# Graph attention layer followed by a routed mixture-of-experts feed-forward

A Trainium2 kernel in raw Bass, and a series of changes to it. Each change is traced through the code, then its result is given.

The kernel works on strips of 128 rows; a first loop, `groups`, takes eight strips at a time. The sync engine loads the rows into `x_sb`, Vector normalises each strip into one of two `xn` buffers, the tensor engine transposes it and multiplies it by `w_aug`, and Vector copies the result into table rows that Pool stores to `table`. Pool also adds every normalised strip into `xn_sum`, from which the tensor engine later forms column sums in `psL` and Vector the mean `xmean`. That first loop also begins the search of the adjacency; later loops go on with it, gather table rows, form the attention output, scatter rows to expert regions and run the experts in blocks. Each engine has its own stream, and counted semaphores such as `v_xn`, `pe_xT`, `pl_sum` and `xg_in` order every exchange between them.

## The inputs

The reference program's inputs, by name, type and shape:

~~~text
x: float32 [8192, 256]
adj: int32 [8192, 8192]
L0_gnn_W: float32 [256, 256]
L0_gnn_a: float32 [512, 1]
L0_ffn_router_w: float32 [32, 256]
L0_ffn_router_b: float32 [32]
L0_ffn_W1: float32 [32, 256, 64]
L0_ffn_b1: float32 [32, 64]
L0_ffn_W2: float32 [32, 64, 256]
L0_ffn_b2: float32 [32, 256]
~~~

## The kernel

This version passes the check below. Parts that the changes do not touch are left out, as marked.

~~~python
import concourse.bass as bass
from concourse import mybir
from collections import namedtuple
from contextlib import ExitStack
P = 128
D = 256
DH = D // P
E = 32
H = 64
ROW = 260
Q = 4
TOP = 8
K = 16
KD = 5
KT = K - KD
GATHERS = KD + 1
RING = 12
STORES = 3
TAIL = 3
FOLD = 8
GROUP = 8
EPS = 1e-5
ALPHA = 0.2
MASK_VAL = -9000000000000000.0
NO_TOKEN = 1.0e6
Does = namedtuple("Does", "ahead search decode attend fetch prepare post place")
def gat_moe(nc, x, adj, gW, ga, rw, rb, W1, b1, W2, b2, out, table, region):
    f32, i32, u32 = mybir.dt.float32, mybir.dt.int32, mybir.dt.uint32
    bf16, f8 = mybir.dt.bfloat16, mybir.dt.float8e4
    ALU, ACT, AX = mybir.AluOpType, mybir.ActivationFunctionType, mybir.AxisListType
    N = x.shape[0]
    NS = N // P
    NG = NS // GROUP
    LAG = NG // 2
    C = N // Q
    WORDS = C // FOLD
    CAND = K * FOLD
    UNIT = 4096
    NONE_WORD = 2.75 - 2 ** FOLD
    SPAN = N + 2 * P
    BLOCKS = NS + E - 1
    NULL_ROW = E // 2 * SPAN
    assert RING % STORES == 0 and RING % 2 == 0 and TAIL % STORES == 0 and 2 * GROUP >= GROUP + GATHERS and BLOCKS // RING <= E and LAG % 2 == 0 and NS % (2 * GROUP) == 0 and NS >= LAG + 4 and 3 * RING <= BLOCKS <= P
    ctx = ExitStack()
    with ctx:
        def sb(name, shape, dt=f32):
            return ctx.enter_context(nc.sbuf_tensor(name, shape, dt))
        def ps(name, shape, dt=f32):
            return ctx.enter_context(nc.psum_tensor(name, shape, dt))
        def sem(name):
            return ctx.enter_context(nc.semaphore(name))
        ident = sb("ident", [P, P])
        ones_f = sb("ones_f", [P, P])
        ones_b = sb("ones_b", [P, P], bf16)
        before = sb("before", [P, P], bf16)
# ... lines 56 to 72 left out
        part_no = sb("part_no", [P, 1])
        pad_row = sb("pad_row", [P, ROW])
        w_aug = sb("w_aug", [P, DH, D + 2])
        w_raw = sb("w_raw", [P, DH, D])
        w_t = sb("w_t", [P, DH, D])
        a_sb = sb("a_sb", [P, DH, 2])
        rw_sb = sb("rw_sb", [E, D])
        rw_t = sb("rw_t", [P, DH, E])
        rb_sb = sb("rb_sb", [P, E])
        x_sb = sb("x_sb", [P, NS, D])
        x_flat = x_sb[:, :, :].rearrange("p s d -> p (s d)")
        w2_sb = x_flat[:, 0:E * D].rearrange("p (e n) -> p e n", e=E)
        w1_sb = x_flat[:, E * D:E * D + E * (DH * H + 1)].rearrange("p (e n) -> p e n", e=E)
        W_STRIP = (E * D + E * (DH * H + 1)) // D
        st = sb("st", [P, GROUP, 6])
        mv = sb("mv", [P, GROUP, 2])
        ve = sb("ve", [P, GROUP])
        rs = sb("rs", [P, GROUP])
        xn = [sb(f"xn{i}", [P, D]) for i in range(2)]
        xT = [sb(f"xT{i}", [P, DH, P]) for i in range(2)]
        xn_sum = sb("xn_sum", [P, D])
        xmean = sb("xmean", [P, DH])
        mean_sb = sb("mean_sb", [1, ROW])
        s1 = sb("s1", [P, NS])
        s2 = sb("s2", [P, NS])
        raw_all = sb("raw_all", [P, Q * C], i32)
        raw = [raw_all[:, q * C:(q + 1) * C] for q in range(Q)]
        sg = [sb(f"sg{i}", [P, Q, C], f8) for i in range(2)]
        top_word = sb("top_word", [P, Q, TOP])
        rest_word = sb("rest_word", [P, Q * TOP])
        word16 = sb("word16", [P, K])
        word_i = sb("word_i", [P, K], i32)
        bits = sb("bits", [P, K, FOLD + 1], i32)
        code = sb("code", [P, CAND])
        key = sb("key", [P, CAND])
        key2 = sb("key2", [P, CAND])
        key16 = sb("key16", [P, K])
        keys = sb("keys", [P, NS, K])
        tails = sb("tails", [P, NS], bf16)
        tail_sign = [sb(f"tail_sign{i}", [P, KT]) for i in range(2)]
        tail_row = [sb(f"tail_row{i}", [P, KT + 3]) for i in range(2)]
# ... lines 114 to 126 left out
        G = [G_all[:, i * GROUP:i * GROUP + GATHERS, :] for i in range(2)]
# ... lines 128 to 183 left out
        psO = [ps(f"psO{i}", [P, 512]) for i in range(2)]
        psT = ps("psT", [P, 512])
        psL = ps("psL", [P, 512])
        psC = psL
        psXn = [psT, psO[0]]
        psX = [psF[0], psW[0]]
        psH = [psL, psW[1]]
        const_in = sem("const_in")
        ffn_in = sem("ffn_in")
        consts = sem("consts")
        v_const = sem("v_const")
        pe_w = sem("pe_w")
        v_w = sem("v_w")
        xg_in = [sem(f"xg_in{i}") for i in range(2)]
        v_st = sem("v_st")
        v_var = sem("v_var")
        pl_rs = sem("pl_rs")
        v_xn = sem("v_xn")
        pe_xT = sem("pe_xT")
        pe_sum = sem("pe_sum")
        pl_sum = sem("pl_sum")
        a_xT = sem("a_xT")
        pe_wh = sem("pe_wh")
        v_wh = sem("v_wh")
        v_s = sem("v_s")
        tab_out = [sem(f"tab_out{i}") for i in range(2)]
        mean_out = sem("mean_out")
        raw_in = [sem(f"raw_in{q}") for q in range(Q)]
        a_sg = sem("a_sg")
        v_top = sem("v_top")
        pe_fold = sem("pe_fold")
        v_fold_w = sem("v_fold_w")
        v_dec = sem("v_dec")
        v_idx = sem("v_idx")
        a_tail = sem("a_tail")
        pe_ends = sem("pe_ends")
        v_ends = sem("v_ends")
        v_to_slot = sem("v_to_slot")
        pe_slot = sem("pe_slot")
        v_slot = sem("v_slot")
        v_slot_s = sem("v_slot_s")
# ... lines 225 to 264 left out
        VP = 8
        VE = 9
        VD = 12
        VS = 5
        VT = 4
        def groups(eng, step):
            for g in range(NG):
                step(g, g % 2, g // 2, g > 0, g + 1 < NG)
        def does(u):
            return Does(ahead=u + LAG + 1 < NS, search=u + LAG < NS, decode=u + LAG - 1 < NS, attend=u < NS, fetch=u + 1 < NS, prepare=u + 2 < NS,
                        post=1 <= u < NS + 1, place=2 <= u < NS + 2)
        def rounds(eng, step):
            def peeled(u0, u1):
                for u in range(u0, u1):
                    step(u, u % 2, does(u))
# ... lines 280 to 287 left out
        def dense_strips(eng, step):
            with eng.Fori(0, NS // 2) as i:
                for par in range(2):
                    step(i * 2 + par, par)
        DV_A = 7
        DV_STRIP = NS * DV_A + 2 + NS * 2 + 1
        PLAN_ROWS = 24
        PLAN_STEPS = PLAN_ROWS + 7
        TURNS = BLOCKS // RING
        def blocks_loop(eng, stages):
            def step(i, r, turn):
                for stage, lag in stages:
                    if not isinstance(i, int) or 0 <= i - lag < BLOCKS:
                        stage(i - lag, (r - lag) % RING, turn if lag <= r else turn - 1)
            eng.wait_ge(v_plan, PLAN_STEPS)
            eng.nop(nofuse=True)
            steps = eng.value_load(steps_i[0:1, 0:1], min_val=1, max_val=BLOCKS + TAIL)
            for r in range(RING):
                step(r, r, 0)
            with eng.Fori(1, TURNS) as turn:
                with eng.If(steps > turn * RING):
                    for r in range(RING):
                        step(turn * RING + r, r, turn)
            with eng.If(steps > TURNS * RING):
                for i in range(TURNS * RING, BLOCKS + TAIL):
                    step(i, i % RING, i // RING)
            return steps
        block = ctx.enter_context(nc.Block())
        @block.sync
        def _(sp):
            sp.dma_start(w_raw[:, :, :], gW.rearrange("(h p) n -> p h n", p=P)).then_inc(const_in, 16)
            def load_group(g, par, i):
                sp.wait_ge(v_xn, g * GROUP + GROUP)
                sp.nop(nofuse=True)
                sp.dma_start(x_sb[:, bass.ds(g * GROUP, GROUP), :],
                             x[bass.ds(g * GROUP * P, GROUP * P), :].rearrange("(r p) d -> p r d", p=P)
                             ).then_inc(xg_in[par], 16)
            def load_strip(t, quarters=range(Q)):
                for q in quarters:
                    sp.wait_ge(a_sg, t * Q + q + 1)
                    sp.nop(nofuse=True)
                    sp.dma_start(raw[q], adj[bass.ds(t * P, P), q * C:(q + 1) * C]).then_inc(raw_in[q], 16)
            def group(g, par, i, behind, ahead):
                load_group(g, par, i)
                load_strip(i, range(2 * par, 2 * par + 2))
            groups(sp, group)
            load_strip(LAG)
            def load_weights(part):
                if part == 0:
                    sp.wait_ge(v_post, W_STRIP * VP + 2 * VP + 3)
                    sp.nop(nofuse=True)
                    sp.dma_start(w2_sb[H:H + 1, :, :], b2.rearrange("(o e) n -> o e n", o=1)).then_inc(ffn_in, 16)
                    with nc.allow_non_contiguous_dma(reason="a small matrix, transposed"):
                        sp.dma_start(w1_sb[0:H, :, DH * H], b1.rearrange("e n -> n e")).then_inc(ffn_in, 16)
# ... lines 342 to 347 left out
            def load_pads(part):
                for e in range(part * E // LAG, (part + 1) * E // LAG):
                    at = e // 2 * SPAN + e % 2 * (SPAN - P)
                    sp.dma_start(region[at:at + P, :], pad_row[:, :]).then_inc(pad_out, 16)
            def step(u, par, do):
                if do.ahead:
                    load_strip(u + LAG + 1)
                if isinstance(u, int) and NS - LAG <= u < NS:
                    load_weights(u - NS + LAG)
                    load_pads(u - NS + LAG)
# ... lines 358 to 400 left out
        def _(pool):
            pool.memset(ones_f[:, :], 1.0).then_inc(consts, 1)
            pool.memset(ones_b[:, :], 1.0).then_inc(consts, 1)
            pool.memset(ident[:, :], 0.0).then_inc(consts, 1)
            pool.memset(minus_half[:, :], -0.5).then_inc(consts, 1)
            pool.wait_ge(consts, 4)
            pool.nop(nofuse=True)
            pool.affine_select(out=ident[:, :], in_=ident[:, :], compare_op=ALU.not_equal, fill=1.0, base=0,
                               pattern=[[-1, P]], channel_multiplier=1).then_inc(consts, 1)
            pool.affine_select(out=before[:, :], in_=ones_b[:, :], compare_op=ALU.is_gt, fill=0.0, base=0,
# ... lines 411 to 429 left out
                pool.iota(tile[:, :], [[by_pair, E // 2], [step_odd, 2]], base=at, channel_multiplier=0,
                          allow_small_or_imprecise_dtypes=True).then_inc(consts, 1)
            pool.iota(token_no[:, :], [[P, NS]], base=0, channel_multiplier=1,
                      allow_small_or_imprecise_dtypes=True).then_inc(consts, 1)
            pool.iota(part_no[:, :], [[0, 1]], base=0, channel_multiplier=1,
                      allow_small_or_imprecise_dtypes=True).then_inc(consts, 1)
            pool.wait_ge(v_const, 11)
            pool.nop(nofuse=True)
            for par in range(2):
                pool.dma_start(table[N:N + 1, par * (ROW // 2):(par + 1) * (ROW // 2)],
                               pad_row[0:1, 0:ROW // 2]).then_inc(tab_out[par], 16)
            def inverse_stds(g):
                pool.wait_ge(v_var, g + 1)
                pool.nop(nofuse=True)
                pool.tensor_tensor(rs[:, :], ve[:, :], minus_half[:, :], ALU.pow).then_inc(pl_rs, 1)
            inverse_stds(0)
            pool.dma_start(region[NULL_ROW:NULL_ROW + P, :], pad_row[:, :]).then_inc(null_out, 16)
            last_row = pool.to_reg(N - 1)
            mean_row = pool.to_reg(N)
            last_region_row = pool.to_reg(NULL_ROW - 1)
            def row_sum(s, r):
                pool.wait_ge(v_xn, s + 1 + 2 * GROUP)
                if s:
                    pool.wait_ge(pl_sum, s)
                pool.nop(nofuse=True)
                pool.tensor_tensor(xn_sum[:, :], xn_sum[:, :], xn[r % 2][:, :], ALU.add).then_inc(pl_sum, 1)
            def group(g, par, i, behind, ahead):
                for r in range(GROUP):
                    row_sum(g * GROUP + r, r)
                if ahead:
                    inverse_stds(g + 1)
                pool.wait_ge(v_wh, g * GROUP + GROUP + 2)
                pool.nop(nofuse=True)
                pool.dma_start(table[bass.ds(g * GROUP * P, GROUP * P), :].rearrange("(r p) d -> p r d", p=P),
                               table_rows_sb[par][:, :, :]).then_inc(tab_out[par], 16)
            groups(pool, group)
            pool.wait_ge(v_wh, NS + 2 + 1)
            pool.nop(nofuse=True)
            pool.dma_start(table[N:N + 1, :], mean_sb[:, :]).then_inc(mean_out, 16)
            pool.wait_ge(v_s, NG)
            pool.nop(nofuse=True)
            pool.wait_ge(tab_out[0], 16 + 8 * NG)
            pool.nop(nofuse=True)
            pool.wait_ge(tab_out[1], 16 + 8 * NG)
            pool.nop(nofuse=True)
            pool.wait_ge(mean_out, 16)
            pool.nop(nofuse=True)
            def gather(par, k0, k1, done):
                for k in range(k0, k1):
                    pool.indirect_dma_start(
                        out=G[par][:, k, :], out_offset=None, in_=table[:, :],
                        in_offset=bass.IndirectOffsetOnAxis(ap=idx[par][:, k:k + 1], axis=0),
                        bounds_check=mean_row if k == 0 else last_row, oob_is_err=False).then_inc(done[par], 16)
            def gather_waits(u, par):
                pool.wait_ge(v_idx, u + 1)
# ... lines 485 to 487 left out
            def inverse_std(w, par):
                pool.wait_ge(v_post, w * VP + 2 * VP + 6)
                pool.nop(nofuse=True)
                pool.tensor_tensor(x1[par][:, D + 1:D + 2], ve2[:, :], minus_half[:, 0:1], ALU.pow).then_inc(pl_rs2, 1)
            def scatter(w, par):
                pool.wait_ge(v_place, w * VE + VE + VE)
                pool.nop(nofuse=True)
                pool.indirect_dma_start(
                    out=region[:, :], out_offset=bass.IndirectOffsetOnAxis(ap=posu[par][:, 0:1], axis=0),
                    in_=x1[par][:, :], in_offset=None, bounds_check=last_region_row, oob_is_err=False
                ).then_inc(sc_out[par], 16)
            def gather_tail(u, par):
                pool.wait_ge(v_tail_idx, u + 1)
                pool.nop(nofuse=True)
                gather(par, KD, GATHERS, gat)
# ... lines 503 to 519 left out
                def dense(t, par):
                    inverse_std(t + NS, par)
                    scatter(t + NS, par)
                dense_strips(pool, dense)
            def store_block(b, r, turn):
                pool.wait_ge(v_y, b + 1 + RING)
                pool.nop(nofuse=True)
                pool.indirect_dma_start(
                    out=out[:, :], out_offset=bass.IndirectOffsetOnAxis(ap=tok[r % STORES][:, 0:1], axis=0),
                    in_=yb[r % STORES][:, :], in_offset=None, bounds_check=last_row, oob_is_err=False
                ).then_inc(y_out[r % STORES], 16)
            steps = blocks_loop(pool, [(store_block, TAIL)])
# ... lines 532 to 541 left out
        def _(act):
# ... lines 543 to 557 left out
            def signs(t, par, q):
# ... lines 559 to 561 left out
                act.activation(sg[par][:, q, :], raw[q], ACT.Sign, bias=minus_half[:, 0:1],
                               saturate=False).then_inc(a_sg, 1)
            def group(g, par, i, behind, ahead):
                for r in range(GROUP):
                    transposes(g * GROUP + r, r)
                    if r % 4 == 2:
                        signs(i, i % 2, 2 * par + r // 4)
            groups(act, group)
            def attention_sum(w, par):
                act.wait_ge(pe_o, w + 3)
                act.wait_ge(v_post, w * VP + 2 * VP)
                act.activation(hh[:, :], psO[par][:, 0:D], ACT.Copy, scale=rden[par][:, 0:1]).then_inc(a_h, 1)
            def elu_exp(w):
                act.wait_ge(v_post, w * VP + 2 * VP + 1)
                act.activation(ex[:, :], um[:, :], ACT.Exp).then_inc(a_ex, 1)
            def transposes2(w):
                act.wait_ge(pe_t2, w + 1)
                act.wait_ge(pe_lg, w + 1)
                act.activation(xT2[:, :, :].rearrange("p h n -> p (h n)"), psT[:, 0:D], ACT.Copy).then_inc(a_x2, 1)
            def softmax_exp(u):
                act.wait_ge(v_sm, u * VS + VS)
                act.activation(pr[:, :], ee[:, :], ACT.Exp, bias=nmx[:, 0:1], accum_out=den[:, 0:1]).then_inc(a_p, 1)
# ... lines 584 to 627 left out
            def copy_xT(b, r, turn):
                act.wait_ge(pe_xb, b + 1)
                act.activation(xTb[r % 2][:, :, :].rearrange("p h n -> p (h n)"), psX[r % 2][:, 0:D],
                               ACT.Copy).then_inc(a_xb, 1)
# ... lines 632 to 644 left out
            blocks_loop(act, [(copy_xT, 1), (hidden, 2), (copy_w1, 0)])
        @block.vector
        def _(v):
            v.sem_inc(v_wh, 2)
            v.sem_inc(v_xn, 2 * GROUP)
            v.sem_inc(v_top, Q)
            v.sem_inc(v_post, 2 * VP)
            v.sem_inc(v_place, VE)
            v.sem_inc(v_y, RING)
            for j in range(FOLD):
                v.memset(fields[:, :, j], 2 * UNIT << j).then_inc(v_const, 1)
            v.memset(fields[:, :, FOLD], 2 * UNIT - 1).then_inc(v_const, 1)
            v.memset(share[:, :], 2.0 / P)
            half = WORDS // 2
            for q in range(Q):
                v.memset(word_no[P // 2:P, q, :], q * C / UNIT)
            v.memset(most_words[:, :], NONE_WORD).then_inc(v_const, 1)
            v.memset(pad_row[:, 0:D + 2], 0.0)
            v.memset(pad_row[:, D + 2:ROW], NO_TOKEN)
            v.memset(pen[:, :], 0.0)
            v.memset(xn_sum[:, :], 0.0)
            for i in range(3):
                v.memset(cum[i][:, :], 0.0)
            v.memset(mean_sb[:, :], 0.0)
            for par in range(2):
                v.memset(x1[par][:, :], 0.0)
                v.memset(w1_b[par][:, :], 0.0)
            v.memset(slot_s[:, :], 0.0).then_inc(v_const, 1)
            v.memset(G_all[:, :, :], 0.0)
            v.wait_ge(consts, 19)
            for par in range(2):
                v.tensor_scalar(hT[par][H:P, :], part_no[H:P, 0:1].to_broadcast([P - H, P]), float(H), None, ALU.is_equal)
            v.tensor_copy(count[:, :], region_base[:, :]).then_inc(v_const, 1)
            for j in range(FOLD):
                v.tensor_scalar(fold_w[:, j, :], ident[:, :], float(1 << j), None, ALU.mult, saturate=False)
            for k in range(2):
                v.tensor_scalar(word_no[0:P // 2, :, k * half:(k + 1) * half],
                                slot_no[0:P // 2, 0:half].unsqueeze(1).to_broadcast([P // 2, Q, half]),
                                float(k * half), 1.0 / UNIT, ALU.add, ALU.mult).then_inc(v_fold_w, 1)
            for h in range(DH):
                v.wait_ge(pe_w, h + 1)
# ... lines 686 to 688 left out
            for h in range(DH):
                v.wait_ge(pe_w, DH + 1)
                v.tensor_copy(w_aug[:, h, D:D + 2], psL[:, 2 * h:2 * h + 2]).then_inc(v_w, 1)
            v.wait_ge(pe_w, DH + 2)
            v.tensor_copy(rw_t[:, :, :], psW[0][:, 0:DH * E].rearrange("p (h e) -> p h e", h=DH)).then_inc(v_w, 1)
            def search(t, q):
                v.wait_ge(pe_fold, t * 2 + q // 2 + 5)
                if q == 0 and (not isinstance(t, int) or t):
                    v.wait_ge(v_dec, t * VD - VD + 5)
                v.nop(nofuse=True)
                v.max(top_word[:, q, :], psF[q // 2][:, q % 2 * WORDS:(q % 2 + 1) * WORDS]).then_inc(v_top, 1)
            def merge_first(t):
                v.wait_ge(v_top, t * Q + 2 * Q)
                v.nop(nofuse=True)
                v.max(word16[:, 0:TOP], top_word[:, :, :].rearrange("p q n -> p (q n)")).then_inc(v_dec, 1)
# ... lines 704 to 708 left out
            def merge_second(t):
                v.wait_ge(v_dec, t * VD + 2)
                v.nop(nofuse=True)
                v.max(word16[:, TOP:K], rest_word[:, :]).then_inc(v_dec, 1)
# ... lines 713 to 749 left out
            def decode_keep(t):
                at = t * VD
                v.wait_ge(v_dec, at + 11)
                v.tensor_copy(keys[:, bass.ds(t, 1), :], key16[:, :].unsqueeze(1)).then_inc(v_dec, 1)
            def x_rows(s):
                return x_sb[:, bass.ds(s, 1), :].rearrange("p o d -> p (o d)")
            def group_stats(g, par, i, r):
                if r == 0:
                    v.wait_ge(xg_in[par], i * 16 + 16)
                    v.nop(nofuse=True)
                v.bn_stats(st[:, r, :], x_rows(g * GROUP + r)).then_inc(v_st, 1)
            def group_variances(g):
                v.wait_ge(v_st, g * 2 * GROUP + GROUP)
                v.nop(nofuse=True)
                for r in range(GROUP):
                    v.bn_aggr(mv[:, r, :], st[:, r, :]).then_inc(v_st, 1)
                v.wait_ge(v_st, g * 2 * GROUP + 2 * GROUP)
                v.tensor_scalar(ve[:, :], mv[:, :, 1], EPS, None, ALU.add).then_inc(v_var, 1)
            def normalise(g, par, r):
                s = g * GROUP + r
                if r == 0:
                    v.wait_ge(pl_rs, g + 1)
                v.wait_ge(pe_xT, s + 1)
                if s >= 2:
                    v.wait_ge(pl_sum, s - 1)
                v.tensor_scalar(xn[r % 2][:, :], x_rows(s), mv[:, r, 0:1], rs[:, r:r + 1],
                                ALU.subtract, ALU.mult).then_inc(v_xn, 1)
            def table_rows(g, par, i, r):
                v.wait_ge(pe_wh, g * GROUP + r + 1 + 2)
                if r == 0:
                    v.wait_ge(tab_out[par], i * 16 + 16)
                v.tensor_copy(table_rows_sb[par][:, r, 0:D + 2], psW[r % 2][:, 0:D + 2]).then_inc(v_wh, 1)
            def prepare(g, par, i, behind, ahead):
                next_i = i if par == 0 else i + 1
                for r in range(GROUP):
                    normalise(g, par, r)
                    if par == 1 and r == 0:
                        search(i, 0)
                        search(i, 1)
                    if behind and par == 0 and r == 0:
                        search(i - 1, 2)
                        search(i - 1, 3)
                        merge_first(i - 1)
                    if behind and par == 0 and r == 1:
                        merge_rest(i - 1)
                        merge_second(i - 1)
                    if behind and par == 0 and r == 2:
                        decode_words(i - 1)
                        decode_bits(i - 1)
                    if behind and par == 0 and r == 3:
                        decode_columns(i - 1)
                        decode_keys(i - 1)
                    if behind and par == 0 and r == 4:
                        decode_first(i - 1)
                        decode_rest(i - 1)
                    if behind and par == 0 and r == 5:
                        decode_second(i - 1)
                        decode_keep(i - 1)
                    if r >= 2:
                        table_rows(g, par, i, r - 2)
                    if ahead and r >= GROUP // 2:
                        for k in range(2):
                            group_stats(g + 1, 1 - par, next_i, (r - GROUP // 2) * 2 + k)
                if ahead:
                    group_variances(g + 1)
                table_rows(g, par, i, GROUP - 2)
                table_rows(g, par, i, GROUP - 1)
                v.wait_ge(v_wh, g * GROUP + GROUP + 2)
                v.tensor_copy(s2[:, bass.ds(g * GROUP, GROUP)], table_rows_sb[par][:, :, D])
                v.tensor_copy(s1[:, bass.ds(g * GROUP, GROUP)], table_rows_sb[par][:, :, D + 1]).then_inc(v_s, 1)
            for r in range(GROUP):
                group_stats(0, 0, 0, r)
            group_variances(0)
            groups(v, prepare)
            search(LAG - 1, 2)
            search(LAG - 1, 3)
            v.wait_ge(pe_sum, 1)
            v.tensor_scalar(xmean[:, :], psL[:, 0:DH], 1.0 / N, None, ALU.mult).then_inc(v_w, 1)
            v.wait_ge(pe_w, DH + 3)
            v.tensor_copy(mean_sb[:, 0:D + 1], psW[0][0:1, 0:D + 1]).then_inc(v_wh, 1)
            v.wait_ge(v_s, NG)
            def indices(u, par):
                v.wait_ge(v_dec, u * VD + VD)
                v.tensor_scalar(idx[par][:, 0:KD], keys[:, bass.ds(u, 1), 0:KD].rearrange("p o k -> p (o k)"), -1.0, float(N),
                                ALU.mult, ALU.add).then_inc(v_idx, 1)
            def slots_of_rows(u, par):
                v.wait_ge(pe_ends, u + 1)
                v.tensor_copy(tail_row[par][:, KT:KT + 2], psW[0][:, D:D + 2]).then_inc(v_ends, 1)
                v.wait_ge(v_ends, 2 * u + 1)
                v.tensor_scalar(begun[:, :], slot_no[:, :], tail_row[par][:, KT:KT + 1], None, ALU.is_ge).then_inc(v_ends, 1)
                v.wait_ge(v_ends, 2 * u + 2)
                if not isinstance(u, int) or u >= 2:
                    v.wait_ge(pe_slot_p, u - 1)
                v.scalar_tensor_tensor(out=to_slot[par][:, :], in0=slot_no[:, :], scalar=tail_row[par][:, KT + 1:KT + 2],
                                       in1=begun[:, :], op0=ALU.is_lt, op1=ALU.mult).then_inc(v_to_slot, 1)
            def rows_of_slots(u, par):
                at = u * VT
# ... lines 847 to 858 left out
            def slot_scores(u, par, i16):
                v.wait_ge(gat[par], i16)
                v.wait_ge(pe_row_s, u)
                v.tensor_scalar(slot_s[:, :], slot_col[par][:, :], G[par][:, KD, D:D + 1], None, ALU.mult).then_inc(v_slot_s, 1)
            def penalties(u):
                v.tensor_scalar(pen[:, 1:K], keys[:, bass.ds(u, 1), 1:K].rearrange("p o k -> p (o k)"), 0.0,
                                MASK_VAL / ALPHA, ALU.is_equal, ALU.mult).then_inc(v_sm, 1)
# ... lines 866 to 878 left out
            def row_weights(u, par):
# ... lines 880 to 882 left out
                v.nop(nofuse=True)
                v.tensor_tensor(diag[:, 0:KD, :], ident[:, :].unsqueeze(1).to_broadcast([P, KD, P]),
                                pr[:, 0:KD].unsqueeze(2).to_broadcast([P, KD, P]), ALU.mult).then_inc(v_diag, 1)
            def slot_weights(u, par):
# ... lines 887 to 891 left out
            def post_min(w):
                v.wait_ge(a_h, w + 3)
                v.tensor_scalar(um[:, :], hh[:, :], 0.0, None, ALU.min).then_inc(v_post, 1)
            def post_elu(w):
                v.wait_ge(a_ex, w + 1)
                v.scalar_tensor_tensor(out=el[:, :], in0=ex[:, :], scalar=-1.0, in1=hh[:, :],
                                       op0=ALU.add, op1=ALU.max).then_inc(v_post, 1)
# ... lines 899 to 903 left out
            def post_stats(w, par):
                v.wait_ge(v_post, w * VP + 2 * VP + 3)
                v.bn_stats(st2[:, :], x1[par][:, 0:D]).then_inc(v_post, 1)
            def post_mean(w, par):
                v.wait_ge(v_post, w * VP + 2 * VP + 4)
                v.nop(nofuse=True)
                v.bn_aggr(x1[par][:, D:D + 2], st2[:, :]).then_inc(v_post, 1)
            def post_variance(w, par, strip):
                v.wait_ge(v_post, w * VP + 2 * VP + 5)
                v.tensor_scalar(ve2[:, :], x1[par][:, D + 1:D + 2], EPS, None, ALU.add).then_inc(v_post, 1)
                v.tensor_copy(x1[par][:, D + 2:D + 3], token_no[:, bass.ds(strip, 1)]).then_inc(v_post, 1)
            def post_norm(w, par):
                v.wait_ge(pl_rs2, w + 1)
                v.tensor_scalar(xn2[:, :], x1[par][:, 0:D], x1[par][:, D:D + 1], x1[par][:, D + 1:D + 2],
                                ALU.subtract, ALU.mult).then_inc(v_post, 1)
            def place_logits(w):
                v.wait_ge(pe_lg, w + 2)
                v.tensor_tensor(lg[:, :], psL[:, 0:E], rb_sb[:, :], ALU.add).then_inc(v_place, 1)
            def place_best(w):
                v.wait_ge(v_place, w * VE + VE + 1)
                v.nop(nofuse=True)
                v.max(lmax[:, :], lg[:, :]).then_inc(v_place, 1)
            def place_argmax(w):
                v.wait_ge(v_place, w * VE + VE + 2)
                v.nop(nofuse=True)
                v.max_index(lidx[:, :], lmax[:, :], lg[:, :]).then_inc(v_place, 1)
            def place_expert(w):
                v.wait_ge(v_place, w * VE + VE + 3)
                v.tensor_copy(ef[:, :], lidx[:, 0:1]).then_inc(v_place, 1)
# ... lines 933 to 981 left out
            def half_up(u, par):
                return (u - par) * 8 + 16
            def half_done(w, par):
                return (w - par) * 8
            def step(u, par, do):
# ... lines 987 to 1013 left out
                if do.post:
                    post_x1(w, 1 - par, x_rows(w), None if isinstance(w, int) and w < 2 else half_done(w, 1 - par))
                if do.attend:
                    slot_weights(u, par)
# ... lines 1018 to 1046 left out
                if do.place:
                    place_ranks(y)
                    place_pick(y)
                    place_position(y, par)
                if isinstance(u, int) and u == NS - 1:
                    flag_parts()
                if isinstance(u, int) and u == NS:
                    flag_sum()
            rounds(v, step)
            v.wait_ge(v_flag, 6)
            flag = v.value_load(flag_i[0:1, 0:1], min_val=0, max_val=4 * P)
            with v.If(flag > 0):
# ... lines 1059 to 1061 left out
                def dense(t, par):
                    A = t * DV_STRIP + 1
                    with v.Fori(0, NS) as b:
                        at = A + b * DV_A
                        v.tensor_scalar(diag[:, 0, :], ident[:, :], s2[:, bass.ds(b, 1)], None, ALU.mult).then_inc(d_v, 1)
                        v.wait_ge(d_in, (t * NS + b) * 16 + 16)
                        v.tensor_scalar(diag[:, 2, :], adj_block[:, :], 0.0, None, ALU.is_gt).then_inc(d_v, 1)
# ... lines 1069 to 1118 left out
            def pick(col, row, of):
                v.wait_ge(v_plan, planned(v.tensor_tensor_reduce(out=le2[:, :], in0=row[:, :], in1=of[:, :], scale=1.0, scalar=0.0,
                                               op0=ALU.mult, op1=ALU.add, accum_out=plan[:, col:col + 1])))
# ... lines 1122 to 1161 left out
        def _(pe):
# ... lines 1163 to 1171 left out
            for fh in range(DH):
# ... lines 1173 to 1175 left out
                for kh in range(DH):
                    mm = pe.transpose(psT[:, kh * P:(kh + 1) * P], w_raw[:, kh, fh * P:(fh + 1) * P], ident[:, :])
                mm.then_inc(pe_w, 1)
            pe.wait_ge(v_w, DH)
            pe.nop(nofuse=True)
            for kh in range(DH):
                for fh in range(DH):
                    mm = pe.matmul(psL[:, 2 * kh:2 * kh + 2], w_t[:, fh, kh * P:(kh + 1) * P], a_sb[:, fh, :],
                                   start=(fh == 0), stop=(fh == DH - 1))
            mm.then_inc(pe_w, 1)
            for h in range(DH):
                mm = pe.transpose(psW[0][:, h * E:(h + 1) * E], rw_sb[:, h * P:(h + 1) * P], ident[0:E, 0:E])
            mm.then_inc(pe_w, 1)
            pe.wait_ge(v_w, 3 * DH)
            def transposes(s, r):
                pe.wait_ge(v_xn, s + 1 + 2 * GROUP)
                pe.wait_ge(a_xT, s + 1)
                pe.nop(nofuse=True)
                for h in range(DH):
                    mm = pe.transpose(psXn[r % 2][:, h * P:(h + 1) * P], xn[r % 2][:, h * P:(h + 1) * P], ident[:, :])
                mm.then_inc(pe_xT, 1)
            def table_rows(s, r):
                pe.wait_ge(a_xT, s + 3)
                pe.wait_ge(v_wh, s + 1)
                pe.nop(nofuse=True)
                for h in range(DH):
                    mm = pe.matmul(psW[r % 2][:, 0:D + 2], xT[r % 2][:, h, :], w_aug[:, h, :],
                                   start=(h == 0), stop=(h == DH - 1))
                mm.then_inc(pe_wh, 1)
            def fold(t, par, h):
                pe.wait_ge(a_sg, t * Q + 2 * h + 2 + Q)
                pe.wait_ge(v_top, t * Q + 2 * h + 2)
                pe.nop(nofuse=True)
                words = psF[h][:, :].rearrange("p (q w) -> p q w", q=2)
                for j in range(FOLD):
                    pe.matmul(words, fold_w[:, j, :], sg[par][:, 2 * h:2 * h + 2, j * WORDS:(j + 1) * WORDS],
                              start=(j == 0), stop=False)
                pe.matmul(words, share[:, :], word_no[:, 2 * h:2 * h + 2, :], start=False, stop=True).then_inc(pe_fold, 1)
            def group(g, par, i, behind, ahead):
                for r in range(GROUP):
                    transposes(g * GROUP + r, r)
                    if r:
                        table_rows(g * GROUP + r - 1, r - 1)
                table_rows(g * GROUP + GROUP - 1, GROUP - 1)
                fold(i, i % 2, par)
            pe.wait_ge(v_fold_w, 2)
            groups(pe, group)
            pe.wait_ge(pl_sum, NS)
            pe.nop(nofuse=True)
            for h in range(DH):
                mm = pe.matmul(psL[:, h:h + 1], xn_sum[:, h * P:(h + 1) * P], ones_f[:, 0:1], start=True, stop=True)
            mm.then_inc(pe_sum, 1)
            pe.wait_ge(v_w, 3 * DH + 2)
            pe.wait_ge(v_wh, NS + 2)
            pe.nop(nofuse=True)
            for h in range(DH):
                mm = pe.matmul(psW[0][0:1, 0:D + 2], xmean[:, h:h + 1], w_aug[:, h, :],
                               start=(h == 0), stop=(h == DH - 1))
            mm.then_inc(pe_w, 1)
            pe.wait_ge(v_wh, NS + 3)
            def tail_ends(u):
                pe.wait_ge(a_tail, 2 * u + 1)
                if not isinstance(u, int) or u:
                    pe.wait_ge(v_slot, u * VT - VT + 1)
                pe.nop(nofuse=True)
                pe.matmul(psW[0][:, D:D + 1], before[:, :], tails[:, bass.ds(u, 1)], start=True, stop=True)
                pe.matmul(psW[0][:, D + 1:D + 2], upto[:, :], tails[:, bass.ds(u, 1)], start=True, stop=True).then_inc(pe_ends, 1)
            def tail_slots(u, par):
                pe.wait_ge(v_to_slot, u + 1)
                pe.wait_ge(a_tail, 2 * u + 2)
                pe.nop(nofuse=True)
                pe.matmul(psW[0][:, 0:KT + 3], to_slot[par][:, :], tail_row[par][:, :], start=True, stop=True
# ... lines 1248 to 1258 left out
            def weighted_sum(u, par):
# ... lines 1260 to 1262 left out
                for k in range(KD):
                    pe.matmul(psO[par][:, 0:D], diag[:, k, :], G[par][:, k, 0:D], start=(k == 0), stop=False)
                pe.wait_ge(v_diag, 3 * u + 3)
                pe.matmul(psO[par][:, 0:D], diag[:, KD, :], G[par][:, KD, 0:D], start=False, stop=True).then_inc(pe_o, 1)
            def post_transposes(w):
                pe.wait_ge(v_post, w * VP + 2 * VP + 8)
                pe.wait_ge(a_x2, w + 1)
                pe.nop(nofuse=True)
                for h in range(DH):
                    mm = pe.transpose(psT[:, h * P:(h + 1) * P], xn2[:, h * P:(h + 1) * P], ident[:, :])
                mm.then_inc(pe_t2, 1)
            def logits(w):
                pe.wait_ge(v_place, w * VE + 7)
                pe.wait_ge(a_x2, w + 2)
                pe.nop(nofuse=True)
                for h in range(DH):
                    mm = pe.matmul(psL[:, 0:E], xT2[:, h, :], rw_t[:, h, :], start=(h == 0), stop=(h == DH - 1))
                mm.then_inc(pe_lg, 1)
            def ranks(w):
                pe.wait_ge(v_place, w * VE + VE + 5)
                pe.matmul(psC[:, 2 * E:3 * E], before[:, :], oh[:, :], start=True, stop=True)
                pe.matmul(psC[:, 3 * E:4 * E], ones_b[:, :], oh[:, :], start=True, stop=True).then_inc(pe_cum, 1)
            def flag_counts():
# ... lines 1286 to 1288 left out
                pe.nop(nofuse=True)
                pe.matmul(psW[0][0:1, 2 * P:2 * P + 1], flagc[:, 0:1], ones_f[:, 0:1], start=True, stop=False)
                pe.matmul(psW[0][0:1, 2 * P:2 * P + 1], flagc[:, 1:2], ones_f[:, 0:1], start=False, stop=True)
                pe.matmul(psW[0][0:1, P:P + NS], ones_b[:, 0:1], tails[:, :], start=True, stop=True).then_inc(pe_flag, 1)
            pe.wait_ge(v_w, 3 * DH + 1)
# ... lines 1294 to 1296 left out
            def step(u, par, do):
# ... lines 1298 to 1314 left out
                if do.post:
                    post_transposes(u - 1)
                if isinstance(u, int) and u == NS:
                    flag_counts()
            rounds(pe, step)
            pe.wait_ge(v_flag, 6)
            flag = pe.value_load(flag_i[0:1, 0:1], min_val=0, max_val=4 * P)
            with pe.If(flag > 0):
                def dense(t, par):
                    with pe.Fori(0, NS) as b:
                        pe.wait_ge(d_v, t * DV_STRIP + 1 + b * DV_A + 1)
                        pe.matmul(psC[:, 0:P], ones_f[:, :], diag[:, 0, :], start=True, stop=True).then_inc(d_pe, 1)
                    with pe.Fori(0, NS) as b:
                        pe.wait_ge(d_a, t * NS + b + 1)
                        pe.transpose(psT[:, 0:P], diag[:, 1, :], ident[:, :]).then_inc(d_pe, 1)
                        pe.wait_ge(d_v, t * DV_STRIP + 1 + NS * DV_A + 2 + 2 * b + 1)
                        pe.wait_ge(d_wh, (t * NS + b) * 16 + 16)
# ... lines 1332 to 1338 left out
            for j, col in ((0, 6), (1, 0)):
                mm = pe.matmul(psC[0:1, j * P:(j + 1) * P], plan[:, col:col + 1], ident[:, :], start=True, stop=True)
            mm.then_inc(pe_plan, 1)
            def block_transposes(b, r, turn):
                pe.wait_ge(v_xb, b + 1)
                for h in range(DH):
                    mm = pe.transpose(psX[r % 2][:, h * P:(h + 1) * P], xnb[r % 2][:, h * P:(h + 1) * P], ident[:, :])
                mm.then_inc(pe_xb, 1)
            def block_hidden(b, r, turn):
                pe.wait_ge(a_xb, b + 1)
                for h in range(DH):
                    mm = pe.matmul(psH[r % 2][:, 0:P], w1_b[r % 2][:, h * H:h * H + P], xTb[r % 2][:, h, :],
                                   start=(h == 0), stop=(h == DH - 1))
                mm.then_inc(pe_h, 1)
            def block_output(b, r, turn):
                e = pe.value_load(plan_i[0:1, bass.ds(b + P, 1)], min_val=0, max_val=E - 1)
# ... lines 1355 to 1361 left out
_INS = ["x", "adj", "L0_gnn_W", "L0_gnn_a", "L0_ffn_router_w", "L0_ffn_router_b",
        "L0_ffn_W1", "L0_ffn_b1", "L0_ffn_W2", "L0_ffn_b2"]
def kernel(**inputs):
    import numpy as np
    import concourse.bacc as bacc
    from concourse.bass_utils import run_bass_kernel_spmd as run
    nc = bacc.Bacc("TRN2", target_bir_lowering=False, num_devices=1)
    arrays, args = {}, []
    for name in _INS:
        a = np.ascontiguousarray(inputs[name])
        arrays[f"in_{name}"] = a
        args.append(nc.dram_tensor(f"in_{name}", a.shape, mybir.dt.from_np(a.dtype), kind="ExternalInput").ap())
    N = arrays["in_x"].shape[0]
    args.append(nc.dram_tensor("out_x", (N, D), mybir.dt.float32, kind="ExternalOutput").ap())
    args.append(nc.dram_tensor("wh_table", (N + 1, ROW), mybir.dt.float32, kind="Internal").ap())
    args.append(nc.dram_tensor("regions", (E // 2 * (N + 2 * P) + P, ROW), mybir.dt.float32, kind="Internal").ap())
# ... lines 1378 to 1380 left out
~~~

## The check

Each version is built for the chip and then run in the instruction-level simulator with its race detector on. The run must end, and the outputs must be finite and agree with the reference within bounds. A version can fail by a data race (a PSUM bank conflict among them), a semaphore race, a deadlock, NaN or inf, wrong values, a read of memory that it has not written, or a refusal by the build. The simulator fills memory that was never written with NaN and refuses most reads of bytes that still belong to an earlier tile.

## Change 1, to the kernel above

~~~diff
--- before.py
+++ after.py
@@ -90,7 +90,6 @@
         rs = sb("rs", [P, GROUP])
         xn = [sb(f"xn{i}", [P, D]) for i in range(2)]
         xT = [sb(f"xT{i}", [P, DH, P]) for i in range(2)]
-        xn_sum = sb("xn_sum", [P, D])
         xmean = sb("xmean", [P, DH])
         mean_sb = sb("mean_sb", [1, ROW])
         s1 = sb("s1", [P, NS])
@@ -201,7 +200,6 @@
         v_xn = sem("v_xn")
         pe_xT = sem("pe_xT")
         pe_sum = sem("pe_sum")
-        pl_sum = sem("pl_sum")
         a_xT = sem("a_xT")
         pe_wh = sem("pe_wh")
         v_wh = sem("v_wh")
@@ -317,8 +315,6 @@
         def _(sp):
             sp.dma_start(w_raw[:, :, :], gW.rearrange("(h p) n -> p h n", p=P)).then_inc(const_in, 16)
             def load_group(g, par, i):
-                sp.wait_ge(v_xn, g * GROUP + GROUP)
-                sp.nop(nofuse=True)
                 sp.dma_start(x_sb[:, bass.ds(g * GROUP, GROUP), :],
                              x[bass.ds(g * GROUP * P, GROUP * P), :].rearrange("(r p) d -> p r d", p=P)
                              ).then_inc(xg_in[par], 16)
@@ -447,15 +443,7 @@
             last_row = pool.to_reg(N - 1)
             mean_row = pool.to_reg(N)
             last_region_row = pool.to_reg(NULL_ROW - 1)
-            def row_sum(s, r):
-                pool.wait_ge(v_xn, s + 1 + 2 * GROUP)
-                if s:
-                    pool.wait_ge(pl_sum, s)
-                pool.nop(nofuse=True)
-                pool.tensor_tensor(xn_sum[:, :], xn_sum[:, :], xn[r % 2][:, :], ALU.add).then_inc(pl_sum, 1)
             def group(g, par, i, behind, ahead):
-                for r in range(GROUP):
-                    row_sum(g * GROUP + r, r)
                 if ahead:
                     inverse_stds(g + 1)
                 pool.wait_ge(v_wh, g * GROUP + GROUP + 2)
@@ -662,7 +650,6 @@
             v.memset(pad_row[:, 0:D + 2], 0.0)
             v.memset(pad_row[:, D + 2:ROW], NO_TOKEN)
             v.memset(pen[:, :], 0.0)
-            v.memset(xn_sum[:, :], 0.0)
             for i in range(3):
                 v.memset(cum[i][:, :], 0.0)
             v.memset(mean_sb[:, :], 0.0)
@@ -771,7 +758,7 @@
                     v.wait_ge(pl_rs, g + 1)
                 v.wait_ge(pe_xT, s + 1)
                 if s >= 2:
-                    v.wait_ge(pl_sum, s - 1)
+                    v.wait_ge(pe_sum, s - 1)
                 v.tensor_scalar(xn[r % 2][:, :], x_rows(s), mv[:, r, 0:1], rs[:, r:r + 1],
                                 ALU.subtract, ALU.mult).then_inc(v_xn, 1)
             def table_rows(g, par, i, r):
@@ -823,7 +810,7 @@
             groups(v, prepare)
             search(LAG - 1, 2)
             search(LAG - 1, 3)
-            v.wait_ge(pe_sum, 1)
+            v.wait_ge(pe_sum, NS)
             v.tensor_scalar(xmean[:, :], psL[:, 0:DH], 1.0 / N, None, ALU.mult).then_inc(v_w, 1)
             v.wait_ge(pe_w, DH + 3)
             v.tensor_copy(mean_sb[:, 0:D + 1], psW[0][0:1, 0:D + 1]).then_inc(v_wh, 1)
@@ -1194,6 +1181,12 @@
                 for h in range(DH):
                     mm = pe.transpose(psXn[r % 2][:, h * P:(h + 1) * P], xn[r % 2][:, h * P:(h + 1) * P], ident[:, :])
                 mm.then_inc(pe_xT, 1)
+                if s == 0:
+                    pe.matmul(psL[:, 0:DH], ident[:, :], pad_row[:, 0:DH], start=True, stop=False)
+                for h in range(DH):
+                    mm = pe.matmul(psL[:, h:h + 1], xn[r % 2][:, h * P:(h + 1) * P], ones_f[:, 0:1], start=False,
+                                   stop=(s == NS - 1 and h == DH - 1))
+                mm.then_inc(pe_sum, 1)
             def table_rows(s, r):
                 pe.wait_ge(a_xT, s + 3)
                 pe.wait_ge(v_wh, s + 1)
@@ -1220,11 +1213,6 @@
                 fold(i, i % 2, par)
             pe.wait_ge(v_fold_w, 2)
             groups(pe, group)
-            pe.wait_ge(pl_sum, NS)
-            pe.nop(nofuse=True)
-            for h in range(DH):
-                mm = pe.matmul(psL[:, h:h + 1], xn_sum[:, h * P:(h + 1) * P], ones_f[:, 0:1], start=True, stop=True)
-            mm.then_inc(pe_sum, 1)
             pe.wait_ge(v_w, 3 * DH + 2)
             pe.wait_ge(v_wh, NS + 2)
             pe.nop(nofuse=True)
~~~

The change replaces Pool's `xn_sum` with per-strip matmuls accumulating in `psL`, counted by `pe_sum`, and drops the `v_xn` wait from `load_group`. Two things are to be checked: whether `psL[:, 0:DH]` starts from zero and accumulates undisturbed until `xmean` is computed, and whether `xg_in[par]` reaches `i * 16 + 16` only once the load that `group_stats` awaits has landed whole.

At strip 0 a matmul with `start=True` multiplies `ident` by `pad_row[:, 0:DH]`, which Vector set to 0.0, so columns 0 and 1 of `psL` become zero with their written bits set. Later sum matmuls carry `start=False` and add. `psL` is [P, 512] fp32, a whole bank, while the loop's transposes, table rows and folds go to `psT`, `psO[0]`, `psW` and `psF`. `xmean` waits for all NS counts. The first place holds.

The loads of groups 0 and 2 both add 16 to `xg_in[0]`. Between them the sync queue has the load of group 1 and four quarters of `load_strip`, asking for `a_sg` 1 to 4. `fold` awaits 6 for strip 0's first two signs, so four counts stand from the start and these waits pass at once.

Both loads can be in flight while `group_stats` waits for 16. The Trainium skill's page "DMA: Bandwidth & Descriptors" says engines finish independently, so two DMAs sharing a semaphore can fill one wait together. `bn_stats` may read rows that have not landed, on a chip too.

Verdict: it fails with a semaphore race.

Result: the version failed with a semaphore race.

~~~text
SemaphoreRace: DVE (I-3667) waits for semaphore $106 xg_in0 >= 16, which can be met by SP (I-53) (incremented it to 16) and also by SP (I-67) (incremented it to 32): on hardware the wait may pass after either.
~~~

## Change 2, to the kernel above

~~~diff
--- before.py
+++ after.py
@@ -90,7 +90,6 @@
         rs = sb("rs", [P, GROUP])
         xn = [sb(f"xn{i}", [P, D]) for i in range(2)]
         xT = [sb(f"xT{i}", [P, DH, P]) for i in range(2)]
-        xn_sum = sb("xn_sum", [P, D])
         xmean = sb("xmean", [P, DH])
         mean_sb = sb("mean_sb", [1, ROW])
         s1 = sb("s1", [P, NS])
@@ -201,7 +200,6 @@
         v_xn = sem("v_xn")
         pe_xT = sem("pe_xT")
         pe_sum = sem("pe_sum")
-        pl_sum = sem("pl_sum")
         a_xT = sem("a_xT")
         pe_wh = sem("pe_wh")
         v_wh = sem("v_wh")
@@ -447,15 +445,7 @@
             last_row = pool.to_reg(N - 1)
             mean_row = pool.to_reg(N)
             last_region_row = pool.to_reg(NULL_ROW - 1)
-            def row_sum(s, r):
-                pool.wait_ge(v_xn, s + 1 + 2 * GROUP)
-                if s:
-                    pool.wait_ge(pl_sum, s)
-                pool.nop(nofuse=True)
-                pool.tensor_tensor(xn_sum[:, :], xn_sum[:, :], xn[r % 2][:, :], ALU.add).then_inc(pl_sum, 1)
             def group(g, par, i, behind, ahead):
-                for r in range(GROUP):
-                    row_sum(g * GROUP + r, r)
                 if ahead:
                     inverse_stds(g + 1)
                 pool.wait_ge(v_wh, g * GROUP + GROUP + 2)
@@ -662,7 +652,6 @@
             v.memset(pad_row[:, 0:D + 2], 0.0)
             v.memset(pad_row[:, D + 2:ROW], NO_TOKEN)
             v.memset(pen[:, :], 0.0)
-            v.memset(xn_sum[:, :], 0.0)
             for i in range(3):
                 v.memset(cum[i][:, :], 0.0)
             v.memset(mean_sb[:, :], 0.0)
@@ -771,7 +760,7 @@
                     v.wait_ge(pl_rs, g + 1)
                 v.wait_ge(pe_xT, s + 1)
                 if s >= 2:
-                    v.wait_ge(pl_sum, s - 1)
+                    v.wait_ge(pe_sum, s - 1)
                 v.tensor_scalar(xn[r % 2][:, :], x_rows(s), mv[:, r, 0:1], rs[:, r:r + 1],
                                 ALU.subtract, ALU.mult).then_inc(v_xn, 1)
             def table_rows(g, par, i, r):
@@ -823,7 +812,7 @@
             groups(v, prepare)
             search(LAG - 1, 2)
             search(LAG - 1, 3)
-            v.wait_ge(pe_sum, 1)
+            v.wait_ge(pe_sum, NS)
             v.tensor_scalar(xmean[:, :], psL[:, 0:DH], 1.0 / N, None, ALU.mult).then_inc(v_w, 1)
             v.wait_ge(pe_w, DH + 3)
             v.tensor_copy(mean_sb[:, 0:D + 1], psW[0][0:1, 0:D + 1]).then_inc(v_wh, 1)
@@ -1194,6 +1183,12 @@
                 for h in range(DH):
                     mm = pe.transpose(psXn[r % 2][:, h * P:(h + 1) * P], xn[r % 2][:, h * P:(h + 1) * P], ident[:, :])
                 mm.then_inc(pe_xT, 1)
+                if s == 0:
+                    pe.matmul(psL[:, 0:DH], ident[:, :], pad_row[:, 0:DH], start=True, stop=False)
+                for h in range(DH):
+                    mm = pe.matmul(psL[:, h:h + 1], xn[r % 2][:, h * P:(h + 1) * P], ones_f[:, 0:1], start=False,
+                                   stop=(s == NS - 1 and h == DH - 1))
+                mm.then_inc(pe_sum, 1)
             def table_rows(s, r):
                 pe.wait_ge(a_xT, s + 3)
                 pe.wait_ge(v_wh, s + 1)
@@ -1220,11 +1215,6 @@
                 fold(i, i % 2, par)
             pe.wait_ge(v_fold_w, 2)
             groups(pe, group)
-            pe.wait_ge(pl_sum, NS)
-            pe.nop(nofuse=True)
-            for h in range(DH):
-                mm = pe.matmul(psL[:, h:h + 1], xn_sum[:, h * P:(h + 1) * P], ones_f[:, 0:1], start=True, stop=True)
-            mm.then_inc(pe_sum, 1)
             pe.wait_ge(v_w, 3 * DH + 2)
             pe.wait_ge(v_wh, NS + 2)
             pe.nop(nofuse=True)
~~~

The change replaces Pool's running `xn_sum` with per-strip matmuls that accumulate in `psL` behind a start matmul on `pad_row`, and counts them with `pe_sum`. Two things are to be checked: whether `psL[:, 0:DH]` starts from zero and accumulates undisturbed until `xmean` is computed, and whether `normalise` overwrites `xn[r % 2]` only after both its transposes and its sum matmuls have read it.

`pad_row[:, 0:D + 2]` is set to 0.0, and the old `psL` columns are copied to `w_aug`, early in Vector's FIFO queue, ahead of the `normalise` of strip 0, whose `v_xn` count `transposes` awaits. At strip 0 the `start=True` matmul writes zeros to columns 0 and 1 of `psL`. The Trainium skill's page "PSUM — Partial Sum Buffer" says a later matmul without that flag adds where the bit is set, and a flagged one clears only its own bank. `psL` fills a bank; the loop's other matmuls write `psT`, `psO[0]`, `psW` and `psF`. `xmean` waits for NS counts, one per strip, and the tensor engine then waits for `v_w` at `3 * DH + 2`, which `xmean` gives.

Strip s reuses the buffer of strip s - 2. `pe_sum` at `s - 1` means strips 0 to s - 2 are summed. Each strip's transposes precede its sums, and matmuls complete in program order, so both reads are over.

Pool's removed adds also delayed `inverse_stds(g + 1)`. It still needs `v_var` at g + 2, which `group_variances` signals behind all eight `normalise` calls reading `rs`.

Verdict: it passes the check.

Result: the version passed the check.

## Change 3, to the kernel above

~~~diff
--- before.py
+++ after.py
@@ -771,7 +771,7 @@
                     v.wait_ge(pl_rs, g + 1)
                 v.wait_ge(pe_xT, s + 1)
                 if s >= 2:
-                    v.wait_ge(pl_sum, s - 1)
+                    v.wait_ge(pe_sum, s - 1)
                 v.tensor_scalar(xn[r % 2][:, :], x_rows(s), mv[:, r, 0:1], rs[:, r:r + 1],
                                 ALU.subtract, ALU.mult).then_inc(v_xn, 1)
             def table_rows(g, par, i, r):
~~~

The change makes `normalise` wait for `s - 1` on `pe_sum` instead of `pl_sum` from the third strip on; Pool's `row_sum` and the closing sum matmuls stay. Two things are to be checked: whether `pe_sum` can reach `s - 1` while `groups` is still running, and whether `xn[r % 2]` is overwritten only after `row_sum` has read it.

`pe_sum` is incremented by `mm.then_inc(pe_sum, 1)` behind the matmuls on `xn_sum`, once in total. Those matmuls stand after `groups(pe, group)` and after `pe.wait_ge(pl_sum, NS)`. `normalise` skips the changed wait for strips 0 and 1; strip 2 asks for `pe_sum` at 1, with the first loop barely begun.

`v_xn` starts at 16, so two strips bring it to 18. The tensor engine transposes strip 1, forms strip 0's table rows and stops in `transposes` for strip 2, which needs 2 + 1 + 16 = 19. Only Vector's `normalise` of strip 2 would make it 19, and that waits for `pe_sum`, whose increment lies behind every remaining strip of the tensor engine's loop. The circle is closed. Pool stands in it too: `row_sum` for strip 2 also needs 19, so `pl_sum` stops at 2, short of NS.

At the second place, `pe_sum` at 1 would imply `pl_sum` at NS, so every `row_sum` would have read its buffer; but no strip from 2 on is ever written. Even one increment would not serve strip 3, which asks for 2.

Verdict: it deadlocks.

Result: the version deadlocked.

~~~text
DeadlockException: Deadlock detected!
simulate(): machine quiescent with 6 timeline(s) still parked — deadlock:
  Core 0: PE waits for DVE, DVE waits for PE.
  The program has branches, so an instruction said to be still to come may never run.
  Core 0: PE is stuck at I-6962 (EventSemaphore, just before kernel.py:1195): v_xn (Sem111) is 18 and must be >= 19. DVE I-3967 (TensorScalarPtr, kernel.py:775) would add 1, but DVE is stuck at it; 61 more instructions would add to it.
  Core 0: DVE is stuck at I-3967 (TensorScalarPtr, kernel.py:775): pe_sum (Sem113) is 0 and must be >= 1. PE I-7684 (Matmult, kernel.py:1226) would add 1, but comes 457 instructions after I-6962, where PE is stuck.
[cut]
~~~

## Change 4, on top of change 2

~~~diff
--- before.py
+++ after.py
@@ -812,7 +812,7 @@
             groups(v, prepare)
             search(LAG - 1, 2)
             search(LAG - 1, 3)
-            v.wait_ge(pe_sum, NS)
+            v.wait_ge(pe_sum, 1)
             v.tensor_scalar(xmean[:, :], psL[:, 0:DH], 1.0 / N, None, ALU.mult).then_inc(v_w, 1)
             v.wait_ge(pe_w, DH + 3)
             v.tensor_copy(mean_sb[:, 0:D + 1], psW[0][0:1, 0:D + 1]).then_inc(v_wh, 1)
~~~

The change lowers the Vector engine's wait before computing `xmean` from `NS` to 1 on `pe_sum`, which counts one increment per strip. Two things are to be checked: whether the waits Vector has passed by then, such as those on `pe_wh` in `table_rows`, cover the last strip's sum matmuls, and whether the tensor engine issues those matmuls into `psL` ahead of the instructions that signal these waits.

On Vector, `groups(v, prepare)` ends the last group's table rows with `table_rows(g, par, i, GROUP - 1)`, which waits for `pe_wh` at `g * GROUP + r + 1 + 2` = NS + 2. The tensor engine's `table_rows` adds one per strip, NS in all, over an offset of two. The wait therefore needs the table matmuls of strip NS - 1, the ones whose `psW[r % 2]` Vector copies next. The `xmean` step comes later in the same Vector stream.

In the tensor engine's `group`, r = 7 calls `transposes` for strip NS - 1, which includes its sum matmuls into `psL`. `table_rows(g * GROUP + GROUP - 1, GROUP - 1)` is issued after it. The Trainium skill's page "TensorE: Matmul & The Clock Gate" says matmuls start and complete in program order, so `pe_wh` at NS + 2 means that all NS sums are in `psL`.

The wait for `pe_sum` at 1 is then already met. One engine makes all its increments in order, so strip 0's alone can bring it to 1. The tensor engine next waits for `v_w` at `3 * DH + 2`, given by `xmean`.

Verdict: it passes the check.

Result: the version passed the check.
